# A change to a kernel

A Trainium2 kernel in raw Bass. Each change is traced through the code before it is run; then its result is given, and at the end why.

## The inputs

From the reference program:

~~~python
kernel_name = 'mk_conv_attn_hybrid_d4_conv_nchw256_r4_712b72'
~~~

The reference program's inputs, by name, type and shape:

~~~text
x: float32 [32, 64, 16, 16]
L0_conv_W: float32 [64, 4]
L0_conv_b: float32 [64]
L1_conv_Wq: float32 [64, 64]
L1_conv_bq: float32 [64]
L1_conv_Wkv: float32 [128, 64]
L1_conv_bkv: float32 [128]
L1_conv_Wproj: float32 [64, 64]
L1_conv_bproj: float32 [64]
L1_conv_dwc_w: float32 [8, 1, 5, 5]
L1_conv_dwc_b: float32 [8]
L1_conv_scale_param: float32 [1, 1, 64]
L2_attn_fc_w: float32 [64, 64]
L2_attn_fc_b: float32 [64]
L2_attn_score_w: float32 [64]
L2_ffn_gate_w: float32 [64, 16]
L2_ffn_gate_b: float32 [16]
L2_ffn_w1: float32 [16, 64, 128]
L2_ffn_w2: float32 [16, 64, 128]
L2_ffn_w3: float32 [16, 128, 64]
L3_attn_qkv_w: float32 [64, 1024]
L3_attn_qkv_b: float32 [1024]
L3_attn_lunchbox: float32 [64, 32]
L3_attn_proj_w: float32 [512, 64]
L3_attn_proj_b: float32 [64]
L3_ffn_gate_w: float32 [64, 16]
L3_ffn_gate_b: float32 [16]
L3_ffn_w1: float32 [16, 64, 128]
L3_ffn_w2: float32 [16, 64, 128]
L3_ffn_w3: float32 [16, 128, 64]
~~~

## The kernel

This version passes the check below. Parts that the changes do not touch are left out, as marked.

~~~python
from contextlib import ExitStack
import numpy as np
import concourse.bass as bass
from concourse import mybir
F32 = mybir.dt.float32
F32R = mybir.dt.float32r
ALU = mybir.AluOpType
ACT = mybir.ActivationFunctionType
AX = mybir.AxisListType
B, C, HH, WW = 32, 64, 16, 16
N = HH * WW
P = 128
Q = B // 2
NT = Q * 2 * 2
NH, HD = 8, C // 8
KS = 5
E, HID = 16, 128
H3 = 8
G = 4
QG = Q // G
BANK = 512
BIG = 1e38
def counter(eng, sem):
    n = [0]
    def then(ins):
        n[0] += 1
        ins.then_inc(sem, 1)
        eng.wait_ge(sem, n[0])
# ... lines 29 to 35 stand in the diff
        ps = st.enter_context(nc.psum_tensor("n_ps", [P, 8, BANK], F32))
# ... lines 37 to 42 stand in the diff
        pairs = sb("n_pairs", [P, P])
        stats = sb("n_stats", [P, Q, 6])
        mv = sb("n_mv", [P, Q, 2])
        gm = sb("n_gm", [P, Q, 2])
# ... lines 47 to 51 left out
        sp_ = sb("n_sp", [P, 8, C])
        braw = sb("n_braw", [P, 3, 2, C])
        upper = sb("n_upper", [P, P])
        small, big_w, x_in = sem("n_small"), sem("n_bigw"), [sem(f"n_x{g}") for g in range(G)]
        pe_ready, mv_ready, gm_ready, var_ready, sd_ready = (
            sem("n_pe"), sem("n_mv"), sem("n_gm"), sem("n_var"), sem("n_sd"))
# ... lines 58 to 63 stand in the diff
            def _(sp):
                sp.dma_start(sp_[:, 0, :], A["L1_conv_scale_param"].rearrange("a b c -> (a b) c").to_broadcast([P, C])
                             ).then_inc(scale_in, 16)
                for g in range(G):
                    sp.dma_start(Xc[:, g * QG:(g + 1) * QG, :], x_v[:, g * QG:(g + 1) * QG, :]).then_inc(x_in[g], 16)
                sp.wait_ge(zeroed, 1)
                for k, src in enumerate((A["L1_conv_bq"][0:C], A["L1_conv_bkv"][0:C], A["L1_conv_bkv"][C:2 * C])):
# ... lines 71 to 76 stand in the diff
                sp.wait_ge(later, 64)
            @block.gpsimd
            def _(pool):
                then = counter(pool, own_p)
# ... lines 81 to 87 stand in the diff
                pool.memset(rows2[0:1, :].bitcast(F32), 1.0)
                pool.memset(rows2[32:33, :].bitcast(F32), 1.0)
            @block.scalar
            def _(act):
# ... lines 92 to 94 left out
                act.dma_start(posw[4:5, :], A["L0_conv_b"].rearrange("(a c) -> a c", a=1)).then_inc(small, 16)
                act.dma_start(pairs[:], A["k_pairs"]).then_inc(big_w, 16)
                act.dma_start(K["ident"][:], A["k_ident"]).then_inc(big_w, 16)
                for half in range(2):
# ... lines 99 to 105 stand in the diff
                act.wait_ge(exp_in, 1)
                act.activation(sp_[:, 2, :], sp_[:, 1, :], ACT.Exp).then_inc(exp_out, 1)
                act.wait_ge(ln_in, 1)
# ... lines 109 to 117 stand in the diff
                for j in range(4):
# ... lines 119 to 124 stand in the diff
                    ins = pe.matmul(ps[0:KS * WW, 2, ix * 8:ix * 8 + 8], selx[:, ix, :], taps[:], start=True, stop=True)
                ins.then_inc(rowk_ps, 1)
# ... lines 127 to 132 stand in the diff
                dve.wait_ge(scale_in, 16)
                then(dve.tensor_scalar(sp_[:, 4, :], sp_[:, 0, :], -1.0, None, ALU.mult))
                dve.tensor_tensor(sp_[:, 1, :], sp_[:, 0, :], sp_[:, 4, :], ALU.min).then_inc(exp_in, 1)
                dve.wait_ge(pe_ready, 1)
                for g in range(G):
                    dve.wait_ge(x_in[g], 16)
                    xg = Xc[:, g * QG:(g + 1) * QG, :]
                    then(dve.tensor_tensor(xg, xg, ps[:, 0, 0:N].unsqueeze(1).to_broadcast([P, QG, N]), ALU.add))
                    for q in range(g * QG, (g + 1) * QG):
                        ins = dve.bn_stats(stats[:, q, :], Xc[:, q, :])
# ... lines 143 to 147 left out
                dve.tensor_scalar(sp_[:, 3, :], sp_[:, 2, :], 1.0, None, ALU.add).then_inc(ln_in, 1)
                dve.wait_ge(ln_in, 1)
                then(dve.tensor_scalar(sp_[:, 4, :], sp_[:, 3, :], -1.0, None, ALU.add))
                then(dve.tensor_scalar(sp_[:, 6, :], sp_[:, 4, :], 0.0, None, ALU.is_equal))
                dve.wait_ge(ln_out, 1)
                then(dve.tensor_tensor(sp_[:, 5, :], sp_[:, 5, :], sp_[:, 6, :], ALU.add))
                then(dve.tensor_tensor(sp_[:, 4, :], sp_[:, 4, :], sp_[:, 6, :], ALU.add))
                then(dve.reciprocal(sp_[:, 7, :], sp_[:, 4, :]))
                then(dve.tensor_tensor(sp_[:, 5, :], sp_[:, 5, :], sp_[:, 2, :], ALU.mult))
                then(dve.tensor_tensor(sp_[:, 5, :], sp_[:, 5, :], sp_[:, 7, :], ALU.mult))
# ... lines 158 to 186 stand in the diff
                                         op0=ALU.mult, op1=ALU.mult).then_inc(norm_ready, 1)
# ... lines 188 to 202 stand in the diff
        loaded, own_v = sem("q_loaded"), sem("q_own")
# ... lines 204 to 219 stand in the diff
            def _(pe):
                for i in range(NT2):
                    if i >= 8 and i % 2 == 0:
                        pe.wait_ge(qk_ev, i // 2 - 3)
                    if i >= 8 and i % 4 == 0:
                        pe.wait_ge(v_ev, i // 4 - 1)
                    for bank, c0, k in ((i // 2 % 4, i % 2 * 4 * C, slice(0, 2)), (4 + i // 4 % 2, i % 4 * 2 * C, slice(2, 3))):
                        w, b = (t[:, k].rearrange("p k b c -> p (k b c)") for t in (wqkv, brow))
                        o = ps[:, bank, c0:c0 + (k.stop - k.start) * 2 * C]
                        pe.matmul(o, xn[:, i // 2, i % 2:N:2], w, start=True, stop=False)
# ... lines 230 to 254 stand in the diff
                def square(g):
                    if g >= 2:
                        act.wait_ge(cubed, g - 1)
                        act.wait_ge(norms, 2 * (g - 2) + 1)
                    act.activation(S[:, g % 2], part(QK, g), ACT.Square).then_inc(squared, 1)
                def sixths(g):
                    act.wait_ge(cubed, g + 1)
                    if g >= 2:
                        act.wait_ge(norms, 2 * (g - 2) + 2)
                    act.activation(S6[:, g % 2], part(QKf, g), ACT.Square).then_inc(sixth, 1)
                def root(g):
                    act.wait_ge(norms, 2 * g + 2)
# ... lines 267 to 303 stand in the diff
                for k in range(1, 4):
                    conv(k)
                root(G - 1)
                for k in range(4, 2 * HD):
                    conv(k)
            def cube(eng, g):
                eng.wait_ge(squared, g + 1)
                eng.tensor_tensor(part(QKf, g), S[:, g % 2], part(QK, g), ALU.mult).then_inc(cubed, 1)
            def scale(eng, g, k0):
                eng.wait_ge(f_ready, g + 1)
                eng.wait_ge(sixth, g + 1)
                v = QKf[:, g * QG:(g + 1) * QG].rearrange("p q a (k c) -> p (q a) k c", c=C)[:, :, k0:k0 + 2]
# ... lines 316 to 326 left out
            def _(dve):
                then = counter(dve, own_v)
                for g in range(G + 3):
# ... lines 330 to 335 left out
                    if 0 <= g - 1 < G:
                        r = slice((g - 1) * QG * 8, g * QG * 8)
                        if g == G:
                            dve.wait_ge(cubed, G - 1)
                            cube(dve, G - 1)
                        dve.wait_ge(squared, g)
                        dve.tensor_reduce(n2[:, r], rows(S[:, (g - 1) % 2]), AX.X, ALU.add).then_inc(norms, 1)
                        dve.wait_ge(sixth, g)
                        dve.tensor_reduce(n6[:, r], rows(S6[:, (g - 1) % 2]), AX.X, ALU.add).then_inc(norms, 1)
                    if 0 <= g - 2 < G:
# ... lines 346 to 348 left out
                        dve.tensor_tensor(n2[:, r], n2[:, r], n6[:, r], ALU.mult).then_inc(f_ready, 1)
                        scale(dve, g - 2, 0)
def stage_attend(nc, sem, A, K, Xc, QKf, V, FM, wproj, X, WR, XD, zeros, zeroed, weights_in):
    with ExitStack() as st:
        def sb(name, shape, dt=F32):
            return st.enter_context(nc.sbuf_tensor(name, shape, dt))
        ps = st.enter_context(nc.psum_tensor("a_ps", [P, 8, BANK], F32))
# ... lines 356 to 363 stand in the diff
        bp = sb("a_bp", [P, 2, C])
        loaded, own_v = sem("a_loaded"), sem("a_own")
        qt_mm, qt_ev, kv_mm, kv_ev = (sem("a_qm"), sem("a_qe"), sem("a_km"), sem("a_ke"))
        nd_mm, y_ready, yf_ready, t_mm, o_ready, pr_mm, pr_ev = (
            sem("a_" + n) for n in ("nm", "yr", "yf", "tm", "or", "pm", "pe"))
        zeros_set = sem("a_zs")
        with nc.Block() as block:
            @block.sync
            def _(sp):
                sp.dma_start(mask[:], A["k_mask"]).then_inc(loaded, 16)
                for b2 in range(2):
                    sp.dma_start(bp[:, b2, :], A["L1_conv_bproj"].rearrange("(a c) -> a c", a=1).to_broadcast([P, C])
                                 ).then_inc(loaded, 16)
                load_weights(sp, A, "L2_ffn", WR, weights_in)
                sp.wait_ge(zeros_set, 1)
                for part in range(PARTS):
                    rows = XD[part].rearrange("(p a b) c -> p a (b c)", p=P, b=4)
                    sp.dma_start(rows, zeros[:].unsqueeze(1).to_broadcast(rows.shape)).then_inc(zeroed, 16)
            @block.tensor
            def _(pe):
# ... lines 384 to 390 left out
                def qt(k):
                    if k >= 2:
                        pe.wait_ge(qt_ev, k - 1)
                    for u in range(4):
                        ins = pe.transpose(ps[:, 2 + k % 2, u * P:(u + 1) * P], QKf[:, 2 * k + u // 2, u % 2, 0:2 * C],
# ... lines 396 to 400 left out
                        qt(q // 2)
                def numden(q):
                    pe.wait_ge(kv_ev, q + 1)
                    pe.wait_ge(qt_ev, q // 2 + 1)
# ... lines 405 to 411 stand in the diff
                    if q == 0:
                        pe.wait_ge(qt_ev, Q // 2)
                    if q >= 2:
                        pe.wait_ge(o_ready, q - 1)
# ... lines 416 to 437 left out
            def _(act):
# ... lines 439 to 442 left out
                for q in range(Q):
# ... lines 444 to 446 left out
                    act.copy(oT[:, q % 2].rearrange("p a n -> p (a n)"), ps[:, 2 + q % 2, 0:2 * P]).then_inc(o_ready, 1)
            @block.gpsimd
            def _(pool):
                pool.memset(zeros[:], 0.0).then_inc(zeros_set, 1)
                for q in range(Q):
# ... lines 452 to 454 left out
                    pool.tensor_tensor(yf[:, q % 2], y[:, q % 2], FM[:, q], ALU.add).then_inc(yf_ready, 1)
            @block.vector
            def _(dve):
                then = counter(dve, own_v)
# ... lines 459 to 466 stand in the diff
                    dve.tensor_tensor(X[:, q], ps[:, 6 + q % 2, 0:2 * P].rearrange("p (a n) -> p a n", a=2),
                                      bp[:].rearrange("p b c -> p (b c)").unsqueeze(1).to_broadcast([P, 2, P]),
# ... lines 469 to 482 stand in the diff
                for q in range(Q - 4, Q):
                    out(q)
class LayerNorm:
    def __init__(self, nc, sem, st, tag, X, out, done, room=None, sq=None):
        self.X, self.out, self.done = X, out, done
        self.xm = st.enter_context(nc.sbuf_tensor(tag + "xm", [P, Q, 2, 2 * C], F32))[:] if room is None else room
        self.sq = st.enter_context(nc.sbuf_tensor(tag + "sq", [P, 2, QG * 4 * C], F32))[:] if sq is None else sq
        self.mean = st.enter_context(nc.sbuf_tensor(tag + "s1", [P, NT], F32))
        self.var = st.enter_context(nc.sbuf_tensor(tag + "s2", [P, NT], F32))
        self.r = st.enter_context(nc.sbuf_tensor(tag + "r", [P, NT], F32))
# ... lines 493 to 497 left out
    def rows(self, t, g):
# ... lines 499 to 526 left out
    def sum(self, dve, then, g):
        s = self.cols(self.mean, g)
        then(dve.tensor_reduce(s, self.rows(self.X, g), AX.X, ALU.add))
        dve.tensor_scalar(s, s, -1.0 / C, None, ALU.mult).then_inc(self.mean_done, 1)
    def variance(self, dve, then, g):
# ... lines 532 to 534 left out
        dve.tensor_scalar(s, s, 1.0 / C, 1e-5, ALU.mult, ALU.add).then_inc(self.var_done, 1)
# ... lines 536 to 546 left out
    def part_vector(self, dve, then, part, more=lambda g: None):
# ... lines 548 to 561 left out
def load_weights(sp, A, L, WR, loaded):
    for k in range(2):
        for n, w in enumerate(("_w1", "_w2")):
            sp.dma_start(WR[k * C:(k + 1) * C, :, n * HID:(n + 1) * HID], A[L + w].rearrange("e d h -> d e h")
                         ).then_inc(loaded, 16)
    sp.dma_start(WR[:, :, 2 * HID:WC], A[L + "_w3"].rearrange("e h o -> h e o")).then_inc(loaded, 16)
# ... lines 568 to 572 left out
def stage_pool(nc, sem, A, K, X, LW):
    with ExitStack() as st:
        def sb(name, shape, dt=F32):
            return st.enter_context(nc.sbuf_tensor(name, shape, dt))
        ps = st.enter_context(nc.psum_tensor("p_ps", [P, 8, BANK], F32))
        H = sb("p_h", [P, Q, 2, 2 * C])
        HT = sb("p_ht", [P, Q * 2, P])
        QT = sb("p_qt", [P, Q * 2, P])
# ... lines 581 to 593 left out
        loaded, later, own_v, zeroed = sem("p_loaded"), sem("p_later"), sem("p_own"), sem("p_zero")
# ... lines 595 to 601 left out
        with nc.Block() as block:
            def weigh(eng, par):
                cb = co[:, par, 1, :].rearrange("p (q b) -> p q b", b=2).unsqueeze(1).to_broadcast([P, C, Q, 2])
                eng.tensor_tensor(BH[:, par].rearrange("p (c q b) -> p c q b", q=Q, b=2),
                                  by_batch(H, par), cb, ALU.mult).then_inc(weighed[par], 1)
# ... lines 607 to 611 left out
            def _(sp):
                for k in range(2):
                    sp.dma_start(wf[:, k, :], A["L2_attn_fc_w"]).then_inc(loaded, 16)
                    sp.dma_start(fb[k * C:(k + 1) * C, :], A["L2_attn_fc_b"].rearrange("(c a) -> c a", a=1)
                                 ).then_inc(loaded, 16)
                sp.wait_ge(zeroed, 1)
                for k in range(2):
                    sp.dma_start(sw[k * C:(k + 1) * C, k:k + 1], A["L2_attn_score_w"].rearrange("(c a) -> c a", a=1)
                                 ).then_inc(loaded, 16)
# ... lines 621 to 631 left out
            def _(pe):
                pe.wait_ge(loaded, 96)
# ... lines 634 to 654 left out
            def _(act):
                ln.scalar(act)
                for k in range(Q // 2):
                    act.wait_ge(ht_mm, k + 1)
                    act.copy(HT[:, 4 * k:4 * k + 4].rearrange("p a n -> p (a n)"), ps[:, k % 2, :]).then_inc(ht_ev, 1)
# ... lines 660 to 666 left out
                for par in range(2):
                    act.copy(AE[:, par].rearrange("p (c b) -> p c b", b=B),
                             co[:, par, 0:1, :].to_broadcast([P, C, B])).then_inc(spread, 1)
            @block.vector
            def _(dve):
# ... lines 672 to 675 left out
                for b2 in range(2):
                    rows = slice(b2 * C, b2 * C + C)
                    dve.tensor_copy(wbd[rows, b2, :], ps[rows, 7, 0:C]).then_inc(w_ev, 1)
# ... lines 679 to 686 left out
                dve.tensor_tensor(dd[:, :, 0, :], m[:, :, 0:B], m[:, :, 1:B + 1], ALU.subtract).then_inc(exp_in, 1)
                dve.tensor_tensor(dd[:, :, 1, :], e[:], m[:, :, 1:B + 1], ALU.subtract).then_inc(exp_in, 1)
# ... lines 689 to 696 left out
                dve.tensor_tensor(co[:, :, 0, :], co[:, :, 0, :], s[:, :, 0:B], ALU.mult).then_inc(a_ready, 1)
# ... lines 698 to 705 left out
BS = 256
PARTS = 2
TH = NT // PARTS
UNIT = 2
NU = -(-(2 * TH * P // BS + E - 1) // UNIT)
NBLK = NU * UNIT
WC = 2 * HID + C
class Mixture:
    def __init__(self, nc, sem, kept, A, K, X, L, WR, XD, YD, GY_last):
        def sb(name, shape, dt=F32):
            return kept.enter_context(nc.sbuf_tensor(L + name, shape, dt))
        self.nc, self.A, self.K, self.X, self.L, self.WR, self.XD, self.YD = nc, A, K, X, L, WR, XD, YD
# ... lines 718 to 732 left out
    def routing_room(self, st, tag, parts, ps, xm=None, sq=None, **lent):
        def sb(name, shape, dt=F32):
            if name in lent:
                return lent[name]
            return st.enter_context(self.nc.sbuf_tensor(self.L + tag + name, shape, dt))
        self.ps = ps
# ... lines 739 to 750 left out
    def blocks_room(self, st, sem, outlives):
        def sb(name, shape, dt=F32):
            return st.enter_context(self.nc.sbuf_tensor(self.L + name, shape, dt))
# ... lines 754 to 768 left out
        self.turned, self.xt_out, self.up1, self.up2, self.down = sems("bt", "bx", "b1", "b2", "bd")
# ... lines 770 to 788 left out
    def unit_rows(self, t, n):
        rows = t.rearrange("(n b p s) c -> n p b (s c)", b=UNIT, p=P, s=BS // P)
# ... lines 791 to 825 left out
    def route_tensor(self, pe, part, between=lambda: None):
        ps, K = self.ps, self.K
# ... lines 828 to 849 left out
        pe.matmul(ps[:, 7, :], K["ones"][:], m, start=True, stop=True).then_inc(self.ranked, 1)
        pe.wait_ge(self.slotted, 2 * part + 2)
    def tensor(self, pe):
        ps, K = self.ps, self.K
        for part in range(PARTS):
            def turn(n, j, i):
# ... lines 856 to 859 left out
                ins.then_inc(self.turned, 1)
# ... lines 861 to 895 left out
    def route_scalar(self, act, part, between=lambda: None):
        ln, ps = self.ln, self.ps
# ... lines 898 to 904 left out
        for k in range(2 * part * KG, 2 * (part + 1) * KG):
# ... lines 906 to 908 left out
            act.copy(self.XS[:, k % 4], ps[:, k % 2, :]).then_inc(self.tr_ev, 1)
# ... lines 910 to 912 left out
    def scalar(self, act):
        ps = self.ps
        for part in range(PARTS):
            def weights(n, j, i):
                act.wait_ge(self.w_in[j % 4], UNIT * self.filled(part, j, i))
                self.free(act, self.down, part, n, 4)
                act.copy(self.wr[:, j % 4, 0], self.wb[:, j % 4]).then_inc(self.w_hi, 1)
# ... lines 920 to 969 left out
    def route_vector(self, dve, then, part, between=lambda: None):
        nc, ln, ps, K, mx = self.nc, self.ln, self.ps, self.K, self.mx
# ... lines 972 to 987 left out
        both = ps[:, 2 + 2 * part:4 + 2 * part, :].rearrange("p g (t a e) -> p g t a e", a=2, e=E)
# ... lines 989 to 992 left out
        for k, one in ((0, one1), (1, key)):
# ... lines 994 to 998 left out
            if k == 1:
                dve.tensor_tensor(m[:, 2], m[:, 1], m[:, 0], ALU.subtract).then_inc(self.exp_in, 1)
# ... lines 1001 to 1018 left out
        then(dve.tensor_tensor_scan(blk[:, 1], K["ones"][:, 0:E].bitcast(F32), blk[:, 0], 0.0, ALU.mult, ALU.add))
# ... lines 1020 to 1024 left out
        for k, one in ((0, one1), (1, key)):
# ... lines 1026 to 1035 left out
    def vector(self, dve, then):
        ps = self.ps
        for part in range(PARTS):
            def weights(n, j):
                dve.wait_ge(self.w_hi, part * NU + n + 1)
                dve.tensor_tensor(self.wr[:, j % 4, 1], self.wb[:, j % 4], self.wr[:, j % 4, 0].bitcast(F32),
                                  ALU.subtract).then_inc(self.w_lo, 1)
# ... lines 1043 to 1048 left out
            def rest(n, j):
                dve.wait_ge(self.h_hi, part * NU + n + 1)
                dve.tensor_tensor(self.hlo[:, j % 2], self.hid[:, j % 2], self.hh[:, j % 2].bitcast(F32),
                                  ALU.subtract).then_inc(self.h_lo, 1)
# ... lines 1053 to 1093 left out
def stage_mixture(nc, sem, mix, first, ready, weights_in, outlives=None):
    with ExitStack() as st:
        ps = st.enter_context(nc.psum_tensor(mix.L + "ps", [P, 8, BANK], F32))
# ... lines 1097 to 1133 left out
def load_linear(sp, A, LW, loaded, zeroed):
    for k in range(2):
        rows = slice(k * C, (k + 1) * C)
        sp.dma_start(LW["wraw"][rows].rearrange("p a c -> p (a c)"), A["L3_attn_qkv_w"]).then_inc(loaded, 16)
        bias = A["L3_attn_qkv_b"].rearrange("(s h d) -> s d h", s=2, d=C)
        sp.dma_start(LW["bq"][rows], bias[0], allow_slow_non_contiguous=True).then_inc(loaded, 16)
        sp.dma_start(LW["bv"][rows], bias[1], allow_slow_non_contiguous=True).then_inc(loaded, 16)
        sp.dma_start(LW["lb"][rows], A["L3_attn_lunchbox"]).then_inc(loaded, 16)
    sp.dma_start(LW["praw"][:], A["L3_attn_proj_w"].rearrange("(j p) o -> p j o", p=P)).then_inc(loaded, 16)
    sp.wait_ge(*zeroed)
    sp.dma_start(LW["pbias"][0:C], A["L3_attn_proj_b"].rearrange("(o a) -> o a", a=1)).then_inc(loaded, 16)
    sp.wait_ge(loaded, 160)
def stage_linear(nc, sem, A, K, X, WR, weights_in, LW, mix, mix_next):
# ... lines 1147 to 1151 left out
    with ExitStack() as st:
        def sb(name, shape, dt=F32):
            return st.enter_context(nc.sbuf_tensor("l_" + name, shape, dt))
        ps = st.enter_context(nc.psum_tensor("l_ps", [P, 8, BANK], F32))
        xn = sb("xn", [P, B // PARTS, 2, C])
# ... lines 1157 to 1191 left out
        with nc.Block() as block:
# ... lines 1193 to 1201 left out
            def _(pe):
# ... lines 1203 to 1226 left out
                def project(k, step):
                    half, jj = step // 4, step % 4
                    if jj == 0:
                        if k >= 2:
                            pe.wait_ge(o_ev, 4 * (k - 1))
                        pe.wait_ge(vl_done, k * H3 + (half + 1) * H3 // 2)
# ... lines 1233 to 1272 left out
            def _(act):
                def high(k, h):
# ... lines 1275 to 1278 left out
                    act.copy(vh[:, k % 2, h], vg[:, n % 4]).then_inc(vh_done, 1)
                def out_rows(k, half):
                    act.wait_ge(o_mm, 2 * k + half + 1)
# ... lines 1282 to 1287 left out
                def tokens(part):
                    ln.part_scalar(act, part)
                    for k in range(part * KP, (part + 1) * KP):
                        act.wait_ge(xt_mm, k + 1)
                        act.copy(xT[:, 4 * (k % KP):4 * (k % KP) + 4].rearrange("p b n -> p (b n)"), ps[:, k % 2, :]).then_inc(xt_ev, 1)
# ... lines 1293 to 1304 left out
            def _(dve):
                then = counter(dve, own_v)
                def prepare():
                    then(dve.memset(wv[:], 0.0))
                    for k in range(2):
                        rows = slice(k * C, (k + 1) * C)
                        dve.tensor_copy(wv[rows, :, k, :], wraw[rows, H3:2 * H3, :]).then_inc(w_ready, 1)
                    dve.tensor_copy(wq[:], wraw[:, 0:H3, :].unsqueeze(2).to_broadcast([P, H3, 2, C])).then_inc(w_ready, 1)
                    then(dve.tensor_copy(pw[:, :, 0, :], praw[:]))
                    dve.tensor_tensor(pw[:, :, 1, :], praw[:], pw[:, :, 0, :].bitcast(F32), ALU.subtract).then_inc(w_ready, 1)
# ... lines 1315 to 1325 left out
                def value(n):
# ... lines 1327 to 1330 left out
                    dve.scalar_tensor_tensor(
# ... lines 1332 to 1334 left out
                        op0=ALU.add, op1=ALU.mult).then_inc(v_ev, 1)
                def low(n):
                    dve.wait_ge(vh_done, n + 1)
                    dve.tensor_tensor(vl[:, n // H3 % 2, n % H3], vg[:, n % 4], vh[:, n // H3 % 2, n % H3].bitcast(F32),
                                      ALU.subtract).then_inc(vl_done, 1)
# ... lines 1340 to 1373 left out
        ps = st.enter_context(nc.psum_tensor("o_ps", [P, 4, BANK], F32))
# ... lines 1375 to 1409 left out
def build(nc, A, out):
    with ExitStack() as ctx:
        def sb(name, shape, dt=F32):
            return ctx.enter_context(nc.sbuf_tensor(name, shape, dt))
        used = []
        def sem(name):
            used.append(nc.alloc_semaphore(name=name))
            return used[-1]
# ... lines 1418 to 1422 left out
        K = {"ident": sb("ident", [P, P]), "iota": sb("iota", [P, NBLK]),
             "fill": sb("fill", [P, TH * P // BS]), "reset": sb("reset", [P, E * TH]),
             "upper": sb("upper", [P, P], F32R), "ones": sb("ones", [P, P], F32R)}
        XD = [nc.dram_tensor(f"blocks_x{h}", (NBLK * BS, P), F32, kind="Internal").ap() for h in range(PARTS)]
        YD = [nc.dram_tensor(f"blocks_y{h}", (NBLK * BS, C), F32, kind="Internal").ap() for h in range(PARTS)]
        zeroed, weights_in = nc.alloc_semaphore(name="zeroed"), nc.alloc_semaphore(name="weights_in")
        with ExitStack() as st:
            def tmp(name, shape, dt=F32):
                return st.enter_context(nc.sbuf_tensor(name, shape, dt))
            Xc = tmp("Xc", [P, Q, N])
            wproj = tmp("wproj", [P, 2, C])
            FM = tmp("FM", [P, Q, 2, 2 * C])
            V = tmp("V", [P, Q, 2, 2 * C + 4])
            QKf = tmp("QKf", [P, Q, 2, 4 * C])
            with ExitStack() as st2:
                xn = st2.enter_context(nc.sbuf_tensor("xn0", [P, Q, N], F32))
# ... lines 1439 to 1448 stand in the diff
            stage_attend(nc, sem, A, K, Xc, QKf, V, FM, wproj, X, WR, XD, zeros, zeroed, weights_in)
        reuse()
        LW = {name: sb("lw_" + name, [P] + shape) for name, shape in (
# ... lines 1452 to 1464 left out
def shape_constants():
    pos = np.zeros((5, 4, P), np.float32)
    for r in range(P):
        for j in range(4):
            n = (r % C) * 4 + j
# ... lines 1470 to 1476 stand in the diff
            for jx in range(WW):
                if 0 <= jx - ix + KS // 2 < KS:
                    selx[dy, jx - ix + KS // 2, ix, dy, jx] = 1
    sely = np.zeros((KS, WW, 2, 2 * HH - 1, WW // 2), np.float32)
    for dy in range(KS):
        for jx in range(WW):
            sely[dy, jx, jx % 2, dy - KS // 2 + HH - 1, jx // 2] = 1
    return {
        "k_pos": pos, "k_pairs": pairs, "k_mask": mask, "k_ident": np.eye(P, dtype=np.float32),
        "k_selx": selx.reshape(KS * KS, WW, KS * WW), "k_sely": sely.reshape(KS * WW, 2, -1),
        "k_iota": np.tile(np.arange(NBLK, dtype=np.float32), (P, 1)),
        "k_fill": np.tile(np.arange(TH * P // BS, dtype=np.float32) * BS, (P, 1)),
        "k_reset": np.tile((np.arange(E * TH) % TH > 0).astype(np.float32), (P, 1)),
# ... lines 1490 to 1500 left out
    arrays, A = {}, {}
# ... lines 1502 to 1504 left out
        A[name] = nc.dram_tensor(f"in_{name}", a.shape, mybir.dt.from_np(a.dtype), kind="ExternalInput").ap()
# ... lines 1506 to 1509 left out
~~~

## The check

Each version is built for the chip and then run in the instruction-level simulator with its race detector on. The run must end, and the outputs must be finite and agree with the reference within bounds. A version can fail by a data race, a semaphore race, a deadlock, NaN or inf, wrong values, a read of memory that it has not written, or a refusal by the build. The simulator fills memory that was never written with NaN and refuses most reads of bytes that still belong to an earlier tile.

## Change 1, to the kernel above

~~~diff
--- before.py
+++ after.py
@@ -29,7 +29,11 @@
     return then
 def bcast(ap, shape):
     return ap.to_broadcast(shape)
-def stage_norm(nc, sem, A, K, Xc, xn, wqkv, brow, rows2, wproj, rowk, epsv):
+def by_depth(ap):
+    return ap.rearrange("p (h d) -> p d h", d=HD)
+def heads(ap):
+    return ap.rearrange("p (d h) -> p d h", d=HD)
+def stage_norm(nc, sem, A, K, Xc, xn, wqkv, brow, rows2, wproj, epsv, T):
     with ExitStack() as st:
         def sb(name, shape, dt=F32):
             return st.enter_context(nc.sbuf_tensor(name, shape, dt))
@@ -37,6 +41,9 @@
         posw = sb("n_posw", [5, C])
         w1 = sb("n_w1", [P, 2, C])
         w2 = sb("n_w2", [P, 2, C])
+        w3 = sb("n_w3", [P, 2, C])
+        sely = sb("n_sely", [KS * WW, 2, 31 * 8])
+        rowk = sb("n_rowk", [KS * WW, HD, 2, 8])
         taps = sb("n_taps", [KS * KS, HD])
         selx = sb("n_selx", [KS * KS, WW, KS * WW])
         pos = sb("n_pos", [5, 4, P])
@@ -58,6 +65,7 @@
         scale_in, bias_in, exp_in, exp_out, ln_in, ln_out = (sem("n_" + n) for n in ("sc", "bi", "ei", "eo", "li", "lo"))
         wt_ready, rowk_ps, later, norm_ready = sem("n_wt"), sem("n_rkp"), sem("n_later"), sem("n_nr")
         own_v, own_p, zeroed = sem("n_ownv"), sem("n_ownp"), sem("n_zero")
+        sely_in, turned, rowk_sb, band_ps, band_sb = (sem("n_" + n) for n in ("sy", "tu", "rks", "bp", "bs"))
         x_v = A["x"].rearrange("(q b) c y w -> (b c) q (y w)", b=2)
         with nc.Block() as block:
             @block.sync
@@ -71,6 +79,7 @@
                     for row in (0, 32):
                         src2 = src.rearrange("(a b c) -> a b c", a=1, b=1).to_broadcast([1, 2, C])
                         sp.dma_start(braw[row:row + 1, k], src2).then_inc(bias_in, 16)
+                sp.dma_start(sely[:], A["k_sely"]).then_inc(sely_in, 16)
                 for name in ("iota", "fill", "reset"):
                     sp.dma_start(K[name][:], A["k_" + name]).then_inc(later, 16)
                 sp.dma_start(upper[:], A["k_upper"]).then_inc(later, 16)
@@ -81,7 +90,11 @@
                 pool.memset(brow[:].bitcast(F32), 0.0).then_inc(zeroed, 1)
                 pool.memset(wqkv[:], 0.0).then_inc(zeroed, 1)
                 pool.memset(wproj[:], 0.0).then_inc(zeroed, 1)
-                pool.memset(K["ones"][:].bitcast(F32), 1.0)
+                then(pool.memset(K["ones"][:].bitcast(F32), 1.0))
+                pool.wait_ge(big_w, 16 * 12)
+                pool.tensor_copy(w2[C:P].rearrange("p a (d h) -> p a d h", d=HD),
+                                 w3[C:P].rearrange("p a (h d) -> p a d h", d=HD)).then_inc(turned, 1)
+                pool.wait_ge(turned, 1)
                 pool.wait_ge(later, 64)
                 pool.tensor_copy(K["upper"][:], upper[:])
                 then(pool.memset(rows2[:].bitcast(F32), 0.0))
@@ -99,7 +112,7 @@
                     act.dma_start(w1[0:C, half, :], A["L1_conv_Wq"]).then_inc(big_w, 16)
                     act.dma_start(w1[C:P, half, :], A["L1_conv_Wkv"][0:C, :]).then_inc(big_w, 16)
                     act.dma_start(w2[0:C, half, :], A["L1_conv_Wkv"][C:2 * C, :]).then_inc(big_w, 16)
-                    act.dma_start(w2[C:P, half, :], A["L1_conv_Wproj"]).then_inc(big_w, 16)
+                    act.dma_start(w3[C:P, half, :], A["L1_conv_Wproj"]).then_inc(big_w, 16)
                 act.dma_start(taps[:], A["L1_conv_dwc_w"].rearrange("d a y x -> (a y x) d"),
                               allow_slow_non_contiguous=True).then_inc(big_w, 16)
                 act.dma_start(selx[:], A["k_selx"]).then_inc(big_w, 16)
@@ -109,9 +122,18 @@
                 act.activation(sp_[:, 5, :], sp_[:, 3, :], ACT.Ln).then_inc(ln_out, 1)
                 act.wait_ge(var_ready, 1)
                 act.activation(sd[:], vg[:], ACT.Sqrt).then_inc(sd_ready, 1)
+                def bands(k):
+                    pj, i4 = k // 4, (k % 4) * 4
+                    act.wait_ge(band_ps, k + 1)
+                    act.copy(T[:, pj, :, i4 * 8:(i4 + 4) * 8].rearrange("p a (u b) -> p u a b", b=8),
+                             ps[:, 4 + k % 4, :].rearrange("p (u a b) -> p u a b", u=4, b=8)).then_inc(band_sb, 1)
+                for k in range(3):
+                    bands(k)
                 act.wait_ge(norm_ready, 1)
                 for q in range(1, Q, 2):
                     act.activation(xn[:, q, :], Xc[:, q, :], ACT.Identity, bias=nmr[:, q:q + 1], scale=rs[:, q:q + 1])
+                for k in range(3, 8):
+                    bands(k)
             @block.tensor
             def _(pe):
                 pe.wait_ge(small, 48)
@@ -119,6 +141,7 @@
                     ins = pe.matmul(ps[:, 0, j * C:(j + 1) * C], pos[:, j, :], posw[:], start=True, stop=True)
                 ins.then_inc(pe_ready, 1)
                 pe.wait_ge(big_w, 16 * 12)
+                pe.wait_ge(turned, 1)
                 pe.transpose(ps[:, 1, 0:P], w1[:].rearrange("p a c -> p (a c)"), K["ident"][:])
                 pe.transpose(ps[:, 1, P:2 * P], w2[:].rearrange("p a c -> p (a c)"), K["ident"][:]).then_inc(wt_ready, 1)
                 for ix in range(WW):
@@ -127,6 +150,17 @@
                 pe.wait_ge(mv_ready, 1)
                 pe.matmul(ps[:, 3, 0:2 * Q], pairs[:], mv[:].rearrange("p q k -> p (q k)"),
                           start=True, stop=True).then_inc(gm_ready, 1)
+                pe.wait_ge(sely_in, 16)
+                pe.wait_ge(rowk_sb, 1)
+                for k in range(8):
+                    pj, i4 = k // 4, (k % 4) * 4
+                    if k >= 4:
+                        pe.wait_ge(band_sb, k - 3)
+                    for u in range(4):
+                        s0 = (HH - 1 - (i4 + u)) * 8
+                        ins = pe.matmul(ps[:, 4 + k % 4, u * P:(u + 1) * P], sely[:, pj, s0:s0 + P],
+                                        rowk[:].rearrange("k d a b -> k (d a b)"), start=True, stop=True)
+                    ins.then_inc(band_ps, 1)
             @block.vector
             def _(dve):
                 then = counter(dve, own_v)
@@ -158,29 +192,36 @@
                 then(dve.scalar_tensor_tensor(out=sp_[:, 6, :], in0=sp_[:, 0, :], scalar=0.0, in1=sp_[:, 5, :],
                                               op0=ALU.max, op1=ALU.add))
                 then(dve.reciprocal(sp_[:, 7, :], sp_[:, 6, :]))
-                dve.tensor_scalar(epsv[:], sp_[:, 7, :], 1e-6, None, ALU.mult)
+                dve.tensor_scalar(heads(epsv[:]), by_depth(sp_[:, 7, :]), 1e-6, None, ALU.mult)
                 dve.wait_ge(gm_ready, 1)
                 then(dve.tensor_copy(gm[:].rearrange("p q k -> p (q k)"), ps[:, 3, 0:2 * Q]))
                 then(dve.tensor_tensor(dm[:], mv[:, :, 0], gm[:, :, 0], ALU.subtract))
                 then(dve.tensor_tensor(dm[:], dm[:], dm[:], ALU.mult))
                 then(dve.tensor_tensor(vg[:], dm[:], gm[:, :, 1], ALU.add))
                 dve.tensor_scalar(vg[:], vg[:], 1e-5, None, ALU.add).then_inc(var_ready, 1)
+                dve.wait_ge(rowk_ps, 1)
+                dve.tensor_copy(rowk[:], ps[0:KS * WW, 2, 0:P].rearrange("k (b a d) -> k d a b", a=2, d=8)
+                                ).then_inc(rowk_sb, 1)
                 dve.wait_ge(wt_ready, 1)
                 dve.wait_ge(zeroed, 3)
                 for b2 in range(2):
                     rows = slice(b2 * C, b2 * C + C)
                     for k in range(2):
-                        dve.tensor_tensor(wqkv[rows, k, b2, :], ps[rows, 1, k * C:(k + 1) * C], sp_[rows, 7, :], ALU.mult)
-                    dve.tensor_copy(wqkv[rows, 2, b2, :], ps[rows, 1, 2 * C:3 * C])
+                        dve.tensor_tensor(heads(wqkv[rows, k, b2, :]), by_depth(ps[rows, 1, k * C:(k + 1) * C]),
+                                          by_depth(sp_[rows, 7, :]), ALU.mult)
+                    dve.tensor_copy(heads(wqkv[rows, 2, b2, :]), by_depth(ps[rows, 1, 2 * C:3 * C]))
                     dve.tensor_copy(wproj[rows, b2, :], ps[rows, 1, 3 * C:4 * C])
                 dve.wait_ge(bias_in, 96)
+                def sorted_heads(t):
+                    return t.rearrange("p k b (d h) -> p (k b) d h", d=HD)
+                def unsorted_heads(t):
+                    return t.rearrange("p k b (h d) -> p (k b) d h", d=HD)
                 for row in (slice(0, 1), slice(32, 33)):
                     b4 = braw[row, 0:2].rearrange("p k b c -> p (k b) c")
                     then(dve.tensor_tensor(b4, b4, sp_[row, 7:8, :].to_broadcast([1, 4, C]), ALU.mult))
-                    then(dve.tensor_copy(brow[row], braw[row]))
-                then(dve.tensor_tensor(brow[row], braw[row], brow[row].bitcast(F32), ALU.subtract))
-                dve.wait_ge(rowk_ps, 1)
-                dve.tensor_copy(rowk[:], ps[0:KS * WW, 2, 0:P].rearrange("k (b a d) -> k d a b", a=2, d=8))
+                    then(dve.tensor_copy(sorted_heads(brow[row]), unsorted_heads(braw[row])))
+                then(dve.tensor_tensor(sorted_heads(brow[row]), unsorted_heads(braw[row]),
+                                       sorted_heads(brow[row]).bitcast(F32), ALU.subtract))
                 dve.wait_ge(sd_ready, 1)
                 then(dve.reciprocal(rs[:], sd[:]))
                 dve.scalar_tensor_tensor(out=nmr[:], in0=gm[:, :, 0], scalar=-1.0, in1=rs[:],
@@ -188,15 +229,13 @@
                 dve.wait_ge(norm_ready, 1)
                 for q in range(0, Q, 2):
                     dve.tensor_scalar(xn[:, q, :], Xc[:, q, :], rs[:, q:q + 1], nmr[:, q:q + 1], ALU.mult, ALU.add)
-def stage_qkv(nc, sem, A, K, xn, wqkv, brow, rows2, rowk, epsv, QKf, V, FM, S):
+def stage_qkv(nc, sem, A, K, xn, wqkv, brow, rows2, epsv, T, QKf, V, FM, S):
     with ExitStack() as st:
         def sb(name, shape, dt=F32):
             return st.enter_context(nc.sbuf_tensor(name, shape, dt))
         ps = st.enter_context(nc.psum_tensor("q_ps", [P, 8, BANK], F32))
         QK = sb("q_qk", [P, Q, 2, 4 * C])
         S6 = sb("q_s6", [P, 2, QG * 2 * 4 * C])
-        T = sb("q_t", [P, 2, 2 * HD, P])
-        sely = sb("q_sely", [KS * WW, 2, 31 * 8])
         dwb = sb("q_dwb", [P, HD])
         n2 = sb("q_n2", [P, Q * 2 * 4])
         n6 = sb("q_n6", [P, Q * 2 * 4])
@@ -204,16 +243,17 @@
         mm, qk_ev, v_ev = sem("q_mm"), sem("q_evac"), sem("q_vev")
         grp_ready, squared, cubed, sixth, norms, roots = (
             sem("q_grp"), sem("q_squared"), sem("q_cubed"), sem("q_sixth"), sem("q_norms"), sem("q_roots"))
-        band_ps, band_sb, conv_mm, conv_ev, s_free, f_ready = (sem("q_" + n) for n in ("bp", "bs", "cm", "ce", "sf", "fr"))
+        conv_mm, conv_ev, f_ready = (sem("q_" + n) for n in ("cm", "ce", "fr"))
         NT2 = 2 * Q
         def part(t, g):
             return t[:, g * QG:(g + 1) * QG].rearrange("p q a c -> p (q a c)")
         def rows(ap):
             return ap.rearrange("p (r c) -> p r c", c=C)
+        def of_depth(t, par, d):
+            return t[:, :, par, 0:2 * C].rearrange("p q (b c) -> p q b c", c=C)[:, :, :, d * NH:(d + 1) * NH]
         with nc.Block() as block:
             @block.sync
             def _(sp):
-                sp.dma_start(sely[:], A["k_sely"]).then_inc(loaded, 16)
                 sp.dma_start(dwb[:], A["L1_conv_dwc_b"].rearrange("(a d) -> a d", a=1).to_broadcast([P, HD])
                              ).then_inc(loaded, 16)
             @block.tensor
@@ -230,25 +270,14 @@
                         ins = pe.matmul(o, rows2[:], b, start=False, stop=True)
                     if i % 2 == 1:
                         ins.then_inc(mm, 1)
-                pe.wait_ge(loaded, 32)
-                for k in range(8):
-                    pj, i4 = k // 4, (k % 4) * 4
-                    if k >= 2:
-                        pe.wait_ge(band_sb, k - 1)
-                    for u in range(4):
-                        s0 = (HH - 1 - (i4 + u)) * 8
-                        ins = pe.matmul(ps[:, 6 + k % 2, u * P:(u + 1) * P], sely[:, pj, s0:s0 + P],
-                                        rowk[:].rearrange("k d a b -> k (d a b)"), start=True, stop=True)
-                    ins.then_inc(band_ps, 1)
                 pe.wait_ge(v_ev, Q // 2)
-                pe.wait_ge(band_sb, 8)
                 for k in range(2 * HD):
                     d, pi = k // 2, k % 2
                     if k >= 2:
                         pe.wait_ge(conv_ev, k - 1)
                     for pj in range(2):
                         ins = pe.matmul(ps[:, 4 + k % 2, 0:B * NH], T[:, pj, 2 * d + pi, :],
-                                        V[:, :, pj, d:2 * C:HD], start=(pj == 0), stop=(pj == 1))
+                                        of_depth(V, pj, d), start=(pj == 0), stop=(pj == 1))
                     ins.then_inc(conv_mm, 1)
             @block.scalar
             def _(act):
@@ -267,37 +296,24 @@
                     r = slice(g * QG * 8, (g + 1) * QG * 8)
                     act.activation(n2[:, r], n2[:, r], ACT.Sqrt).then_inc(roots, 1)
                     act.activation(n6[:, r], n6[:, r], ACT.Sqrt).then_inc(roots, 1)
-                def bands(k):
-                    pj, i4 = k // 4, (k % 4) * 4
-                    act.wait_ge(band_ps, k + 1)
-                    act.copy(T[:, pj, :, i4 * 8:(i4 + 4) * 8].rearrange("p a (u b) -> p u a b", b=8),
-                             ps[:, 6 + k % 2, :].rearrange("p (u a b) -> p u a b", u=4, b=8)).then_inc(band_sb, 1)
                 def conv(k):
                     d, pi = k // 2, k % 2
                     act.wait_ge(conv_mm, k + 1)
-                    act.activation(FM[:, :, pi, d:2 * C:HD], ps[:, 4 + k % 2, 0:B * NH].rearrange("p (q h) -> p q h", q=Q),
+                    act.activation(of_depth(FM, pi, d),
+                                   ps[:, 4 + k % 2, 0:B * NH].rearrange("p (q b h) -> p q b h", q=Q, b=2),
                                    ACT.Identity, bias=dwb[:, d:d + 1]).then_inc(conv_ev, 1)
                 for g in range(G):
                     for j in range(g * QG // 2, (g + 1) * QG // 2):
                         act.wait_ge(mm, 2 * j + 2)
                         act.copy(V[:, 2 * j:2 * j + 2, :, 0:2 * C],
                                  ps[:, 4 + j % 2, :].rearrange("p (q a c) -> p q a c", q=2, a=2)).then_inc(v_ev, 1)
-                    if g == G - 1:
-                        act.wait_ge(loaded, 32)
-                        bands(0)
-                        bands(1)
                     act.wait_ge(qk_ev, (g + 1) * QG)
                     square(g)
-                    if g == G - 1:
-                        bands(2)
                     if g >= 1:
                         sixths(g - 1)
-                    if g == G - 1:
-                        bands(3)
                     if g >= 2:
                         root(g - 2)
-                for k in range(4, 8):
-                    bands(k)
+                act.wait_ge(loaded, 16)
                 sixths(G - 1)
                 conv(0)
                 root(G - 2)
@@ -356,8 +372,8 @@
         W = P + 2 * NH
         QT = sb("a_qt", [P, Q, 2, P])
         mask = sb("a_mask", [P, P])
-        BD = sb("a_bd", [P, Q, W])
-        z = sb("a_z", [P, 2, 2, 2 * NH])
+        BD = sb("a_bd", [P, Q, 2, C + NH])
+        z = sb("a_z", [P, 2, 4, NH])
         y = sb("a_y", [P, 2, 2, P])
         yf = sb("a_yf", [P, 2, 2, P])
         oT = sb("a_ot", [P, 2, 2, P])
@@ -405,7 +421,7 @@
                     if q >= 2:
                         pe.wait_ge(y_ready, q - 1)
                     for par in range(2):
-                        ins = pe.matmul(ps[:, q % 2, par * W:(par + 1) * W], QT[:, q, par, :], BD[:, q, :],
+                        ins = pe.matmul(ps[:, q % 2, par * W:(par + 1) * W], QT[:, q, par, :], BD[:, q].rearrange("p b w -> p (b w)"),
                                         start=True, stop=True)
                     ins.then_inc(nd_mm, 1)
                 def turn(q):
@@ -459,8 +475,10 @@
                 dve.wait_ge(loaded, 48)
                 for q in range(Q):
                     dve.wait_ge(kv_mm, q + 1)
-                    dve.tensor_tensor(BD[:, q, 0:P], ps[:, 4 + q % 2, 0:P], mask[:], ALU.mult)
-                    dve.tensor_tensor(BD[:, q, P:W], mask[:, 0:P:HD], ps[:, 4 + q % 2, P:P + 1].to_broadcast([P, 2 * NH]),
+                    m = mask[:].rearrange("p (b c) -> p b c", b=2)
+                    dve.tensor_tensor(BD[:, q, :, 0:C], ps[:, 4 + q % 2, 0:P].rearrange("p (b c) -> p b c", b=2), m, ALU.mult)
+                    dve.tensor_tensor(BD[:, q, :, C:C + NH], m[:, :, 0:NH],
+                                      ps[:, 4 + q % 2, P:P + 1].unsqueeze(1).to_broadcast([P, 2, NH]),
                                       ALU.mult).then_inc(kv_ev, 1)
                 def out(q):
                     dve.wait_ge(pr_mm, q + 1)
@@ -469,14 +487,14 @@
                                       ALU.add).then_inc(pr_ev, 1)
                 for q in range(Q):
                     dve.wait_ge(nd_mm, q + 1)
-                    nd = ps[:, q % 2, 0:2 * W].rearrange("p (a w) -> p a w", w=W)
-                    then(dve.tensor_scalar(z[:, q % 2], nd[:, :, P:W], 1e-6, None, ALU.add))
+                    nd = ps[:, q % 2, 0:2 * W].rearrange("p (a w) -> p a w", w=C + NH)
+                    then(dve.tensor_scalar(z[:, q % 2], nd[:, :, C:C + NH], 1e-6, None, ALU.add))
                     then(dve.reciprocal(z[:, q % 2], z[:, q % 2]))
                     if q >= 2:
                         dve.wait_ge(yf_ready, q - 1)
-                    dve.tensor_tensor(y[:, q % 2].rearrange("p a (h d) -> p a h d", d=HD),
-                                      nd[:, :, 0:P].rearrange("p a (h d) -> p a h d", d=HD),
-                                      z[:, q % 2].unsqueeze(3).to_broadcast([P, 2, 2 * NH, HD]),
+                    dve.tensor_tensor(y[:, q % 2].rearrange("p a (b d h) -> p (a b) d h", b=2, d=HD),
+                                      nd[:, :, 0:C].rearrange("p a (d h) -> p a d h", d=HD),
+                                      z[:, q % 2].unsqueeze(2).to_broadcast([P, 4, HD, NH]),
                                       ALU.mult).then_inc(y_ready, 1)
                     if q >= 4:
                         out(q - 4)
@@ -1439,10 +1457,10 @@
                 wqkv = st2.enter_context(nc.sbuf_tensor("wqkv", [P, 3, 2, C], F32))
                 brow = st2.enter_context(nc.sbuf_tensor("brow", [P, 3, 2, C], F32R))
                 rows2 = st2.enter_context(nc.sbuf_tensor("rows2", [P, P], F32R))
-                rowk = st2.enter_context(nc.sbuf_tensor("rowk", [KS * WW, HD, 2, 8], F32))
+                T = st2.enter_context(nc.sbuf_tensor("bands", [P, 2, 2 * HD, P], F32))
                 epsv = st2.enter_context(nc.sbuf_tensor("epsv", [P, C], F32))
-                stage_norm(nc, sem, A, K, Xc, xn, wqkv, brow, rows2, wproj, rowk, epsv)
-                stage_qkv(nc, sem, A, K, xn, wqkv, brow, rows2, rowk, epsv, QKf, V, FM,
+                stage_norm(nc, sem, A, K, Xc, xn, wqkv, brow, rows2, wproj, epsv, T)
+                stage_qkv(nc, sem, A, K, xn, wqkv, brow, rows2, epsv, T, QKf, V, FM,
                           S=X[:].rearrange("p (g q) a c -> p g (q a c)", g=2))
             WR = ctx.enter_context(nc.sbuf_tensor("WR", [P, E, WC], F32, side="right"))
             zeros = ctx.enter_context(nc.sbuf_tensor("zeros", [P, 4 * P], F32, side="right"))
@@ -1470,7 +1488,7 @@
             jj, ii = np.float32(n % WW) / np.float32(WW - 1), np.float32(n // WW) / np.float32(HH - 1)
             pos[:, j, r] = (jj, ii, np.float32(1) - jj, np.float32(1) - ii, 1)
     pairs = np.kron(np.eye(P // 2), np.full((2, 2), 0.5)).astype(np.float32)
-    mask = np.kron(np.eye(P // HD), np.ones((HD, HD))).astype(np.float32)
+    mask = np.kron(np.eye(2), np.kron(np.ones((HD, HD)), np.eye(NH))).astype(np.float32)
     selx = np.zeros((KS, KS, WW, KS, WW), np.float32)
     for dy in range(KS):
         for ix in range(WW):
~~~

### Trace

1. Inventory, in diff order.
   - Helpers `by_depth` and `heads`; both stage signatures lose `rowk`, gain `T`.
   - `stage_norm` gains `w3`, `sely`, `rowk` and five semaphores. SP loads `sely`. Pool copies `w3[C:P]` to `w2[C:P]` permuted.
   - ACT loads Wproj into `w3` and runs `bands` into `T`. PE waits on `turned` and runs the band matmuls in banks 4-7.
   - DVE writes `epsv`, `wqkv` and `brow` permuted, and `rowk` earlier.
   - `stage_qkv` loses T, sely and the bands. Its `loaded` total falls from 32 to 16. Conv uses `of_depth`.
   - `stage_attend`: BD becomes [P,Q,2,72], z becomes [P,2,4,8], and nd, y and the mask are re-indexed.
   - `build` allocates `bands`.

2. Does every needed load precede the Pool copy? `big_w` receives pairs, ident, 2 x 4 weight loads, taps and selx, which is 12 DMAs. `pool.wait_ge(big_w, 16 * 12)` is therefore the full count, 192, so no partial completion can satisfy it. The copy covers [64, 2, 8, 8] on both sides, starts at partition 64, and each core uses its own partitions. PE has both `big_w` 192 and `turned` 1 before it transposes w2. The half w2[0:C] is still a DMA. The `own_p` numbers come from the counter itself, so wrapping the `ones` memset shifts its later waits consistently.

3. Can the new waits form a circle? Pool needs only the ACT-issued loads before `turned`, and these have no printed dependency on Pool. Its three `zeroed` increments precede the wait. PE then issues the transposes, the selx matmuls (`rowk_ps`) and the gm matmul after `mv_ready`, then waits `sely_in` and `rowk_sb`. DVE passes gm_ready, signals `var_ready`, waits `rowk_ps`, and signals `rowk_sb`. All its predecessors on PE are already issued. SP reaches sely after `zeroed` 1. ACT gets var_ready, does Sqrt, then bands 0-2. None of these needs anything issued behind it.

4. Band slots: k=0..3 use banks 4..7 with no wait. k=4 uses bank 4 and waits band_sb 1, so band 0 is out. k=6 waits 3, satisfied by the early ACT trips. k=7 waits 4, and ACT supplies this with `bands(3)` after `norm_ready`. Does norm_ready depend on PE band 7? DVE's chain to it needs wt_ready, bias_in and sd_ready, all earlier, so no. The other norm matmuls use banks 0, 1, 2 and 3, so ACT's band reads meet no other engine. Only the fourth matmul of a band increments; the skill page on TensorE says matmuls complete in program order, so one increment covers the four.

5. Is T wholly written before conv? k gives pj=k//4 and columns i4*8 to i4*8+32: 0-31, 32-63, 64-95 and 96-127 for each pj, over all 16 depth/parity entries. The sely slice starts at 15*8=120 and ends its run at 0, so the highest end is 248, exactly the width. The first reader is in the next block, after `stage_norm`'s Block ends; xn crosses in the same manner, also without a semaphore. T's only writer is ACT and its only reader is PE in the other block.

6. Removed waits in stage_qkv. Conv k=0 writes bank 4, last read by the V evacuations; `pe.wait_ge(v_ev, Q // 2)` is 8, all eight of them. Bands no longer use banks 6 and 7 there, and T is filled in `stage_norm`, before its Block ends, so band_sb protects nothing in stage_qkv. `dwb` is now the only printed increment on `loaded`, and `act.wait_ge(loaded, 16)` stands before conv(0). Could another engine still ask for 32? Both old printed waits are gone; the unprinted DVE lines are not guessed at.

7. Layout of weights: before, channel = h*8+d. The transpose puts W's columns on partitions and W's rows on free columns. `heads(wqkv) <- by_depth(ps)` sends source column h*8+d to d*8+h for q, k and v, with the scale `by_depth(sp_)` matched. epsv is permuted likewise. Both sides have 8 by 8 dims, and the two-input multiplies have one PSUM input.

8. Biases: the scaling of `b4` stays unsorted on both sides. Then brow gets sorted copies. For row 32 the subtraction reads unsorted braw and sorted brow, at equal logical positions; each write is under `then`. The (k b) merge is legal because k's step 128 is 2*64. The operands have three free dims, and the in-place output addresses the same elements as its second input.

9. Wproj is the one whose input side must move. Its columns are w2's free axis, permuted by Pool: w2[.., d*8+h] = w3[.., h*8+d]. After the transpose, partition index is the sorted input channel and columns 3C:4C are unpermuted outputs. So `wproj` copied plainly is right, and `bp` needs no change.

10. Conv: `of_depth` takes q, b and channels d*8..d*8+7, giving 16*2*8=256 elements, matching `B * NH`. The order (q,b,h) equals the old d:128:8 order. The skill page on SBUF describes operands as a 4-D layout, and partition plus three free dims fits. FM is written in the same sorted order, with shape [P,16,2,8] on both sides of the activation. First d=0 takes 0-7, last d=7 takes 56-63, both inside the 64; V's columns past 128 stay out.

11. Attention mask: kron(eye(2), kron(ones(8,8), eye(8))) is 1 for equal b and equal h at index d*8+h. BD's first 64 columns per b use it. Its last 8 use `m[:, :, 0:NH]`, the d=0 entries, so head h sums all depths of h. Flattened, BD[:, q] is 2*72=144=W. One parity fills 144 columns and two fill 288, under 512. Splitting by w=72 gives four blocks in (par, b) order.

12. z is [P,4,8] from columns 64:72. y's (a b) merge has steps 128 and 64, legal; its (d,h) matches nd's and z is broadcast over d. yf adds FM in the same order. Is any norm upset? `rows` reduces over all C of one batch, which a permutation leaves alone except for summation order. `then` still separates z's write, reciprocal and use.

13. Is rowk safe where it now stands? `dve.wait_ge(rowk_ps, 1)` precedes its read of 80 partitions of bank 2, and PE reads rowk only after `rowk_sb`. Bank 2 has no later writer in the stage. Space: norm grows by T's 16 KiB, w3 and sely, while qkv, with QK at 32 KiB and S6 at 16 KiB beyond that, loses sely and rowk. The larger stage shrinks.

14. Weighing: no fault has appeared. The riskiest new access is PE's transpose of w2, now half DMA and half Pool; it is closed by `pe.wait_ge(turned, 1)` after the full `big_w` wait. The numeric risk is a missed permutation, and q, k, v, biases, eps, mask, conv and the projection input all agree. The forecast is a pass, with leftover doubt in the unprinted lines.

Verdict before the run: it passes the check (chance of passing: 88 in 100).

### Result

The version passed the check. It also gave the right result on a Trainium2 chip.

## Why change 1 passed

A near version failed with a data race:

~~~text
RaceCondition: Serialization hazard (Pool instruction with Q7 core 4 writing SBUF partitions 64-79 then Pool instruction with Q7 core 0 writing SBUF partitions 64-79): the earlier instruction is Pool instruction #8 and engine Pool is only synchronized with Pool instructions through #4 when the current instruction issues; two Q7 cores both reading, or both writing, the same 16 SBUF partitions at the same time can corrupt data and hang the Pool engine (seen on trn2 hardware). Make the Pool engine wait for the earlier instruction's completion before it issues the current one.
Earlier instruction:
I-75 :  PL Memset out=[dt.float32@ones_set:[[128, 128], [1, 128]]] mode=Const constant=1065353216 
[cut]
~~~

From that version to this one:

~~~diff
--- before.py
+++ after.py
@@ -91,8 +91,9 @@
                 pool.memset(wqkv[:], 0.0).then_inc(zeroed, 1)
                 pool.memset(wproj[:], 0.0).then_inc(zeroed, 1)
-                pool.memset(K["ones"][:].bitcast(F32), 1.0)
+                then(pool.memset(K["ones"][:].bitcast(F32), 1.0))
                 pool.wait_ge(big_w, 16 * 12)
-                for half in range(2):
-                    pool.tensor_copy(heads(w2[C:P, half]), by_depth(w3[C:P, half])).then_inc(turned, 1)
+                pool.tensor_copy(w2[C:P].rearrange("p a (d h) -> p a d h", d=HD),
+                                 w3[C:P].rearrange("p a (h d) -> p a d h", d=HD)).then_inc(turned, 1)
+                pool.wait_ge(turned, 1)
                 pool.wait_ge(later, 64)
                 pool.tensor_copy(K["upper"][:], upper[:])
@@ -141,5 +142,5 @@
                 ins.then_inc(pe_ready, 1)
                 pe.wait_ge(big_w, 16 * 12)
-                pe.wait_ge(turned, 2)
+                pe.wait_ge(turned, 1)
                 pe.transpose(ps[:, 1, 0:P], w1[:].rearrange("p a c -> p (a c)"), K["ident"][:])
                 pe.transpose(ps[:, 1, P:2 * P], w2[:].rearrange("p a c -> p (a c)"), K["ident"][:]).then_inc(wt_ready, 1)
~~~

The version could most easily have broken at Pool's new copy into `w2[C:P]`. A Pool instruction's Q7 cores are counted from the operand's start partition. The copy starts at 64, so core 0 handles 64-79, which core 4 handled in the `ones` memset starting at 0. The GPSIMD skill page says that successive Pool instructions are no barrier between cores. The deciding rule comes from the message: two cores both reading, or both writing, the same 16 partitions need a completion wait between them.

Here `then(pool.memset(K["ones"]...))` increments `own_p` and makes Pool wait before the copy. The `big_w` wait counts only DMAs that do not wait for the memset, so it cannot do this. After the copy, `pool.wait_ge(turned, 1)` orders it before `pool.tensor_copy(K["upper"][:], upper[:])`, which returns to the map from partition 0. The `later` wait counts only DMAs that do not wait for the copy.

The near version had a bare memset and no Pool wait on `turned`. Its message names the `ones_set` memset, core 4, then core 0, on 64-79. The later instruction is cut off and is likely the first `w3` copy. A missing `turned` wait alone was not run. The near version also split the copy into two halves and PE waited for 2; one copy and a wait for 1 agree here.

The trace in hindsight. The forecast was right, but the trace missed the main risk. Step 2 decided it: "each core uses its own partitions" is false across the two instructions, since 64-79 belong to core 4 in the memset and core 0 in the copy. It treated the new `then` as a counter shift and did not test the order it creates. Step 14 named "PE's transpose of w2" as "the riskiest new access"; the near run puts the hazard between Pool instructions. Step 3 checked `turned` for deadlock only.

The 12 DMAs, the sely end at 248, W=144 and the 256 conv elements recount correctly. The pass settles the permutations and the build's acceptance of the space. Step 13's space comparison and step 6's doubt about DVE rested on left-out lines.

To carry over. When a change adds a Pool instruction whose operand starts at another partition than its neighbours' operands, recompute which Q7 core handles each group of 16 partitions. Then look for a Pool wait on the completion of the earlier Pool instruction, or a Pool drain, both before and after the new one; a wait on the counts of DMAs that do not wait for that instruction does not serve.
